# A change to a kernel

A Trainium2 kernel in raw Bass. Each change is traced through the code before it is run; then its result is given, and at the end why.

## The inputs

From the reference program:

~~~python
kernel_name = 'mk_adj_resnorm_d2_adj_r2_10c3be'
~~~

The reference program's inputs, by name, type and shape:

~~~text
x: float32 [128, 64, 384]
adj: float32 [128, 64, 64]
L0_gnn_Wq: float32 [384, 384]
L0_gnn_bq: float32 [384]
L0_gnn_Wk: float32 [384, 384]
L0_gnn_bk: float32 [384]
L0_gnn_Wv: float32 [384, 384]
L0_gnn_bv: float32 [384]
L0_gnn_beta: float32 []
L1_gnn_Wl: float32 [2, 384, 384]
L1_gnn_bl: float32 [2, 384]
L1_gnn_Ws: float32 [2, 384, 384]
L1_gnn_bs: float32 [2, 384]
L1_gnn_Wr: float32 [2, 384, 384]
L1_gnn_br: float32 [2, 384]
L1_gnn_ln_w: float32 [2, 384]
L1_gnn_ln_b: float32 [2, 384]
~~~

## The kernel

This version passes the check below. Parts that the changes do not touch are left out, as marked.

~~~python
from contextlib import ExitStack
import concourse.bass as bass
from concourse import mybir
F32 = mybir.dt.float32
F32R = mybir.dt.float32r
ALU = mybir.AluOpType
ACT = mybir.ActivationFunctionType
AX_X = mybir.AxisListType.X
B, N, D, H = 128, 64, 384, 12
HD = D // H
P = 128
KC = D // P
GRAPHS = P // N
T = 2
TOK = T * P
UNITS = B * N // TOK
# ... lines 17 to 20 left out
NW = 9
BANK = 512
MW = D + 2
# ... lines 24 to 30 left out
EARLY, MID, LATE, FINAL = 2, 1, 0, -1
LEFT, RIGHT, SELF = 0, 1, 2
W_V, W_Q, W_K, W_LATE = 0, 1, 2, 3
# ... lines 34 to 38 left out
    def unit(self, stage):
        return self.s + stage
# ... lines 41 to 44 left out
    def count(self, stage, per, k):
        value = (self.s + stage) * per + k
        return value if value > 0 else None
# ... lines 48 to 55 left out
def entries(l):
    return slice(0, T + l, 1 + l)
def need(eng, sem, value):
    if value is not None:
        eng.wait_ge(sem, value)
# ... lines 61 to 63 left out
def resnorm_kernel(nc, x, xT, adj, adjT, w, w_qk, cols, bv, vectors, out):
    ctx = ExitStack()
    with ctx:
        def sb(name, shape, dt=F32):
            return ctx.enter_context(nc.sbuf_tensor(name, shape, dt))
        def sem(name):
            return ctx.enter_context(nc.semaphore(name))
        w_hi = sb("w_hi", [P, NW, KC, D], F32R)
        w_lo = sb("w_lo", [P, NW, KC, D], F32R)
        kT = sb("kT", [P, KC, TOK])
        ident = sb("ident", [P, P])
        hlr = sb("hlr", [P, T, 2, MPAD])
        rows = sb("rows", [P, 9, D])
        x_in = sb("x_in", [P, 2, T, D])
        xT_in = sb("xT_in", [P, 2, KC, TOK])
# ... lines 79 to 83 left out
        xT_hi = sb("xT_hi", [P, KC, TOK], F32R)
        xT_lo = sb("xT_lo", [P, KC, TOK], F32R)
        qT = sb("qT", [P, KC, TOK])
# ... lines 87 to 94 left out
        late = sb("late", [P, 9 * D])
        h_self = late[:, 0:2 * D].rearrange("p (t d) -> p t d", t=T)
        c0 = late[:, 2 * D:4 * D].rearrange("p (t d) -> p t d", t=T)
        c1 = [late[:, at:at + 2 * D].rearrange("p (t d) -> p t d", t=T) for at in (4 * D, 7 * D)]
        self_turned = late[:, 6 * D:7 * D]
        x0_hi, x0_lo = (tile[:, :, :, :].rearrange("p t k i -> p (t k i)").rearrange("p (k n) -> p k n", k=KC)
# ... lines 101 to 103 left out
        qk_raw = late[:, 0:2 * KC * D].rearrange("p (m n k c) -> p m n k c", m=KC, n=2, k=KC)
        w_raw = [late[:, r * KC * D:(r + 1) * KC * D].rearrange("p (k d) -> p k d", k=KC)
# ... lines 106 to 130 left out
        bank = [ctx.enter_context(nc.psum_tensor(f"bank{i}", [P, BANK], F32)) for i in range(8)]
        S_BANKS = bank[0:4]
        V_BANKS = [bank[3], bank[0]]
        QK_BANKS = [bank[1], bank[2], bank[2]]
        FIRST_V_BANKS = [[bank[4], bank[5]], [bank[6], bank[7]]]
        FIRST_QK_BANKS = [[bank[1], bank[2], bank[3]], [bank[1], bank[2], bank[5]]]
        FIRST_PT_BANKS = [bank[3], bank[0], bank[4]]
        PT_BANKS = [bank[3], bank[0], bank[1]]
        O_BANKS = [bank[3], bank[0]]
        H_BANKS = [bank[1], bank[2]]
        FIRST_H_BANKS = [bank[5], bank[4]]
        HT_BANKS = [bank[6], bank[7]]
        U_BANK = [bank[5], bank[6]]
        HLR_BANKS = [[bank[4], bank[6], bank[7], bank[5]], [bank[7], bank[4], bank[5], bank[6]]]
        AT_BANK = [bank[4], bank[7]]
        SELF_BANKS = [[bank[6], bank[7]], [bank[4], bank[5]]]
        CTX_BANKS = [[bank[5], bank[4]], [bank[6], bank[7]]]
        LAST = UNITS - 1
        LAST_U_BANK = [bank[5], bank[6]]
        LAST_HLR_BANKS = [[bank[4], bank[0], bank[4], bank[0]], [bank[6], bank[7], bank[6], bank[7]]]
        LAST_AT_BANK = bank[3]
        LAST_TILE_BANKS = [bank[4], bank[5]]
        LAST_SELF_BANKS = [[bank[1], bank[1]], [bank[0], bank[0]]]
        LAST_CTX_BANKS = [[bank[2], bank[3]], [bank[1], bank[3]]]
# ... lines 155 to 161 stand in the diff
        bq_scaled = sem("bq_scaled")
        mask_steps, consts_set, tiles_cleared = sem("mask_steps"), sem("consts_set"), sem("tiles_cleared")
        x_loaded = [sem(f"x_loaded{i}") for i in range(2)]
        xT_loaded = [sem(f"xT_loaded{i}") for i in range(2)]
        adj_loaded = [sem(f"adj_loaded{i}") for i in range(2)]
        adjT_loaded = [sem(f"adjT_loaded{i}") for i in range(2)]
        xhi_ready, xlo_ready = sem("xhi_ready"), sem("xlo_ready")
        qk_psum, qk_ready = sem("qk_psum"), sem("qk_ready")
# ... lines 170 to 184 left out
        hlr_psum, hlr_ready = sem("hlr_psum"), sem("hlr_ready")
# ... lines 186 to 204 left out
            sem(n) for n in ("end_den", "end_stats", "end_aggr", "end_eps", "end_rs"))
        y_eps, y_rs, y_sh = sem("y_eps"), sem("y_rs"), sem("y_sh")
        y_ready, y_stored = sem("y_ready"), [sem(f"y_stored{i}") for i in range(2)]
        def context(unit, l):
            return c0 if l == 0 else c1[unit % 2]
        def v_banks(unit):
# ... lines 211 to 216 stand in the diff
            return FIRST_PT_BANKS[n] if unit == 0 else PT_BANKS[n]
        def u_bank(unit, l):
            return LAST_U_BANK[l] if unit == LAST else U_BANK[l]
        def hlr_bank(unit, l, t, m):
            return (LAST_HLR_BANKS if unit == LAST else HLR_BANKS)[l][2 * t + m]
        def aT_bank(unit, l):
# ... lines 223 to 231 left out
        def _(sp):
            def load_xT(st, ahead):
                need(sp, xlo_ready, st.count(ahead - 2, 1, 1))
                slot = st.slot(ahead)
                sp.dma_start(xT_in[:, slot], xT[st.unit(ahead)]).then_inc(xT_loaded[slot], 16)
            def load_x(st, ahead):
                slot = st.slot(ahead)
                need(sp, x_added, st.count(ahead - 2, 2, 2))
                sp.dma_start(x_in[:, slot], x[st.unit(ahead)]).then_inc(x_loaded[slot], 16)
                load_adj(st.unit(ahead))
            def load_adj(unit):
                slot = unit % 2
                sp.dma_start(adj_in[:, slot], adj[unit]).then_inc(adj_loaded[slot], 16)
                for g in range(GRAPHS):
                    half = slice(g * N, (g + 1) * N)
                    sp.dma_start(adjT_in[half, slot, :, half], adjT[unit, half]).then_inc(adjT_loaded[slot], 16)
            def raw_weight(n):
                if n in (3, 4):
                    sp.wait_ge(wqk_hi_set, 2 * KC)
                    sp.wait_ge(wqk_lo_set, 2 * KC)
                elif n == 5:
                    sp.wait_ge(wv_hi_set, KC)
                    sp.wait_ge(wv_lo_set, KC)
                else:
                    sp.wait_ge(w_hi_set, n - 5)
                    sp.wait_ge(w_lo_set, n - 5)
                sp.dma_start(w_raw[n % RAW], w[n]).then_inc(raw_in[n % RAW], 16)
            def move_v(st, stage):
                need(sp, v_staged, st.count(stage, 2, 2))
                need(sp, o_scaled, st.count(stage - 1, 2, 2))
                for g in range(GRAPHS):
                    for half in range(2):
# ... lines 264 to 272 stand in the diff
            sp.wait_ge(tiles_cleared, 4)
            def begin(st):
                load_adj(0)
                load_xT(st, EARLY + 1)
                sp.dma_start(bv_row, bv.partition_broadcast(P)).then_inc(bv_in, 16)
                raw_weight(3)
                raw_weight(4)
                sp.dma_start(x_in[:, 0], x[0]).then_inc(x_loaded[0], 16)
                raw_weight(5)
            def second(st):
                load_adj(1)
                sp.dma_start(x_in[:, 1], x[1]).then_inc(x_loaded[1], 16)
                move_v(st, MID)
                sp.dma_start(rows[:, 1:9, :].rearrange("p r d -> p (r d)"), vectors.partition_broadcast(P)
                             ).then_inc(rows_in, 16)
# ... lines 288 to 292 left out
            def step(st):
# ... lines 294 to 303 left out
                if st.has(FINAL) and st.unit(FINAL) == LAST:
                    for t in range(T):
                        need(sp, y_ready, st.count(FINAL, 2, t + 1))
                        sp.dma_start(out[LAST][:, t], context(LAST, 1)[:, t]).then_inc(y_stored[LAST % 2], 16)
                elif st.has(FINAL):
                    need(sp, y_ready, st.count(FINAL, 2, 2))
                    sp.dma_start(out[st.unit(FINAL)], context(st.unit(FINAL), 1)).then_inc(y_stored[st.slot(FINAL)], 16)
# ... lines 311 to 313 left out
            for i in range(2):
                sp.wait_ge(y_stored[i], 8 * UNITS + (16 if i == LAST % 2 else 0))
        @block.tensor
        def _(pe):
            def product(o, pairs, first=True, final=True):
                last = len(pairs) - 1
                for n, ((l_hi, l_lo), (r_hi, r_lo)) in enumerate(pairs):
                    nc.tensor.matmul(o, l_hi, r_hi, start=first and n == 0, stop=False)
                    nc.tensor.matmul(o, l_hi, r_lo, start=False, stop=False)
                    done = nc.tensor.matmul(o, l_lo, r_hi, start=False, stop=final and n == last)
                return done
            def weight(n, kc, lo=0, hi=D):
                return w_hi[:, n, kc, lo:hi], w_lo[:, n, kc, lo:hi]
            def x_tiles(unit):
                return (x0_hi, x0_lo) if unit == 0 else (xT_hi, xT_lo)
            def project_v(st, stage):
                unit = st.unit(stage)
                need(pe, xhi_ready, st.count(stage, 1, 1))
                need(pe, xlo_ready, st.count(stage, 1, 1))
# ... lines 333 to 335 left out
                hi, lo = x_tiles(unit)
                for t in range(T):
                    tok = slice(t * P, (t + 1) * P)
                    for kc in range(KC):
                        if unit == 0 and t == 0:
                            pe.wait_ge(wv_hi_set, kc + 1)
                            pe.wait_ge(wv_lo_set, kc + 1)
                        done = product(v_banks(unit)[t][:, 0:D], [((hi[:, kc, tok], lo[:, kc, tok]), weight(W_V, kc))],
                                       first=kc == 0, final=kc == KC - 1)
                    done.then_inc(v_psum, 1)
# ... lines 346 to 353 stand in the diff
                    need(pe, v_staged, st.count(MID, 2, 2))
                if m == 2 and unit >= 2:
                    need(pe, qk_ready, st.count(EARLY, 6, 4))
                for n, wn in enumerate((W_Q, W_K)):
# ... lines 358 to 366 stand in the diff
                if st.unit(stage) >= 2:
                    need(pe, v_staged, st.count(stage, 2, 2))
                if st.unit(stage) >= 2:
                    need(pe, hT_ready, st.count(stage - 1, 5, 2))
                need(pe, o_scaled, st.count(stage - 1, 2, 2))
                need(pe, pT_ready, st.count(stage - 1, 3, 3))
                for t in range(T):
                    for m in range(HC):
                        for g in range(GRAPHS):
                            tok = slice(t * P + g * N, t * P + (g + 1) * N)
                            for r in range(ROWG):
                                part = slice(r * HD, (r + 1) * HD)
                                col = (t * HC + m) * N
                                done = nc.tensor.matmul(S_BANKS[r][g * N:(g + 1) * N, col:col + N],
                                                        qT[part, m, tok], kT[part, m, tok], start=True, stop=True)
                done.then_inc(s_psum, 1)
            def transpose_probs(st):
# ... lines 384 to 387 left out
                elif st.has(EARLY):
                    need(pe, v_staged, st.count(EARLY, 2, 2))
                    need(pe, qk_ready, st.count(EARLY, 6, 2))
                for t in range(T):
                    need(pe, p_ready, st.count(MID, 2, t + 1))
                    for j in range(PAIRS):
                        n = t * PAIRS + j
                        m, r = j // 2, j % 2
                        done = nc.tensor.transpose(pT_bank(unit, n // 4)[:, (n % 4) * P:(n % 4 + 1) * P],
                                                   probs[:, t, m, r].rearrange("p s k -> p (s k)"), ident[:, :])
                        if n % 4 == 3:
                            done.then_inc(pT_psum, 1)
            def attend(st):
                need(pe, v_moved, st.count(MID, 64, 64))
                for t in range(T):
                    need(pe, pT_ready, st.count(MID, 3, 2 + t))
                    o = O_BANKS[t][:, 0:H * VW].rearrange("p (h d) -> p h d", h=H)
                    for j in range(PAIRS):
                        h = ROWG * (j // 2) + j % 2
                        for g in range(GRAPHS):
                            v = v_halves[:, t, g, :].rearrange("p (s j d) -> p s j d", s=2, j=PAIRS)
                            done = nc.tensor.matmul(o[g * N:(g + 1) * N, h:h + 3:2, :],
                                                    pT[:, t * PAIRS + j, g * N:(g + 1) * N],
                                                    v[:, :, j, :], start=True, stop=True)
                    done.then_inc(o_psum, 1)
            def transpose_h(st):
# ... lines 414 to 416 left out
                for t in range(T):
                    need(pe, h0_ready, st.count(MID, 2, t + 1))
                    for kc in range(KC):
                        done = nc.tensor.transpose(h_bank(st.unit(MID), t)[:, kc * P:(kc + 1) * P],
                                                   h0[:, st.h_slot(MID), t, kc * P:(kc + 1) * P], ident[:, :])
                    done.then_inc(hT_psum, 1)
            def transpose_z(st):
                need(pe, self_ready, st.count(LATE, 4, 2))
                need(pe, z_ready, st.count(LATE, 2, 2))
                for kc in range(KC):
                    for t in range(T):
                        at = (kc % 2) * TOK + t * P
                        done = nc.tensor.transpose(HT_BANKS[kc // 2][:, at:at + P],
                                                   c0[:, t, kc * P:(kc + 1) * P], ident[:, :])
                    if kc != 0:
                        done.then_inc(hT_psum, 1)
            def gram(st, l):
                if l == 0:
                    need(pe, self_ready, st.count(LATE, 4, 0))
                for t in range(T):
                    need(pe, hT_ready, st.count(LATE, 5, t + 1 if l == 0 else 5))
                    for kc in range(KC):
                        for g in range(GRAPHS):
                            a = hT[:, t, kc, g * N:(g + 1) * N]
                            done = nc.tensor.matmul(u_bank(st.unit(LATE), l)[g * N:(g + 1) * N, t * N:(t + 1) * N], a, a,
                                                    start=kc == 0, stop=kc == KC - 1)
                done.then_inc(u_psum, 1)
            def project_h(st, l, t, m, dst):
                return product(dst[:, 0:D], [((hT_hi[:, t, kc, :], hT_lo[:, t, kc, :]), weight(W_LATE + 3 * l + m, kc))
                                             for kc in range(KC)])
            def project_side(st, l, t, m):
                if st.unit(LATE) == 0 and t == 0 and m == LEFT:
                    pe.wait_ge(w_hi_set, 2 + 3 * l)
                    pe.wait_ge(w_lo_set, 2 + 3 * l)
# ... lines 451 to 454 left out
                if t == 0 and m == RIGHT or t == 1 and m == LEFT:
# ... lines 456 to 459 left out
            def project_sides(st, l):
                for t in range(T):
                    for m in (LEFT, RIGHT):
                        project_side(st, l, t, m)
            def transpose_e(st, l):
                need(pe, hlr_ready, st.count(LATE, 8, 4 * l + 1))
                for t in range(T):
                    need(pe, e_ready, st.count(LATE, 4, 2 * l + t + 1))
                    done = nc.tensor.transpose(aT_bank(st.unit(LATE), l)[:, t * P:(t + 1) * P],
                                               e_di[:, t].rearrange("p s k -> p (s k)"), ident[:, :])
                done.then_inc(eT_psum, 1)
            def project_self(st, l, t):
                if st.unit(LATE) == 0 and t == 0:
                    pe.wait_ge(w_hi_set, 3 + 3 * l)
                    pe.wait_ge(w_lo_set, 3 + 3 * l)
                need(pe, hlr_ready, st.count(LATE, 8, 4 * l + 2 + t))
                project_h(st, l, t, SELF, SELF_BANKS[l][t]).then_inc(self_psum, 1)
            def mix(st, l):
                need(pe, hlr_ready, st.count(LATE, 8, 4 * l + 4))
                need(pe, aT_ready, st.count(LATE, 2, l + 1))
                for m in (LEFT, RIGHT):
                    for t in range(T):
                        for g in range(GRAPHS):
                            rows_of, o = slice(g * N, (g + 1) * N), turn(t, g)
                            done = nc.tensor.matmul(CTX_BANKS[l][t][o * N:(o + 1) * N, 0:MW], aT[rows_of, t, m, rows_of],
                                                    hlr[rows_of, t, m, 0:MW], start=m == LEFT, stop=m == RIGHT)
                        if m == RIGHT:
                            done.then_inc(ctx_psum, 1)
            pe.wait_ge(mask_steps, 2)
            for n in range(PREWARM):
                nc.tensor.matmul(bank[7][:, 0:P], ident[:, :], ident[:, :], start=True, stop=True)
# ... lines 491 to 505 left out
            def next_to_last(st):
# ... lines 507 to 516 left out
                project_side(st, 1, 0, LEFT)
                project_side(st, 1, 0, RIGHT)
                project_side(st, 1, 1, LEFT)
# ... lines 520 to 536 left out
            def last_left_and_gram(st, t):
# ... lines 538 to 541 left out
                for kc in range(KC):
                    need(pe, z_hi, KC * t + kc + 1)
                    need(pe, z_lo, KC * t + kc + 1)
                    done = product(LAST_HLR_BANKS[1][2 * t + LEFT][:, 0:D],
                                   [((hT_hi[:, t, kc, :], hT_lo[:, t, kc, :]), weight(W_LATE + 3 + LEFT, kc))],
                                   first=kc == 0, final=kc == KC - 1)
                    if kc == 0:
                        last_gram(st, t)
                done.then_inc(hlr_psum, 1)
            def last_gram(st, t):
# ... lines 552 to 554 left out
                for kc in range(KC):
                    for g in range(GRAPHS):
                        a = hT[:, t, kc, g * N:(g + 1) * N]
                        done = nc.tensor.matmul(LAST_TILE_BANKS[t][g * N:(g + 1) * N, 0:N], a, a,
                                                start=kc == 0, stop=kc == KC - 1)
                done.then_inc(tile_u, 1)
# ... lines 561 to 570 left out
            def last_mix(st, l, t):
# ... lines 572 to 580 left out
                for m in (LEFT, RIGHT):
                    for g in range(GRAPHS):
                        rows_of, o = slice(g * N, (g + 1) * N), turn(t, g)
                        done = nc.tensor.matmul(LAST_CTX_BANKS[l][t][o * N:(o + 1) * N, 0:MW], aT[rows_of, t, m, rows_of],
                                                hlr[rows_of, t, m, 0:MW], start=m == LEFT, stop=m == RIGHT)
                done.then_inc(ctx_psum, 1)
            def last_transpose_z(st, t):
                need(pe, z_ready, st.count(LATE, 2, t + 1))
                for kc in range(KC):
                    done = nc.tensor.transpose(LAST_Z_BANKS[t][:, kc * P:(kc + 1) * P],
                                               c0[:, t, kc * P:(kc + 1) * P], ident[:, :])
                done.then_inc(z_psum, 1)
            def last(st):
                gram(st, 0)
                last_side(st, 0, 0, LEFT)
# ... lines 596 to 599 left out
                last_side(st, 0, 1, LEFT)
# ... lines 601 to 615 left out
            def step(st):
                late, mid, early = st.has(LATE), st.has(MID), st.has(EARLY)
# ... lines 618 to 626 left out
                if st.unit(LATE) == LAST:
                    last(st)
# ... lines 629 to 631 left out
                if late:
# ... lines 633 to 638 left out
                if early:
# ... lines 640 to 642 left out
                if late:
# ... lines 644 to 646 left out
                if early:
# ... lines 648 to 650 left out
                if late:
# ... lines 652 to 657 left out
                if late:
                    project_self(st, 1, 1)
                if early:
                    scores(st, EARLY)
                if late:
                    mix(st, 1)
# ... lines 664 to 675 stand in the diff
                    nc.scalar.activation(w_hi[:, W_V, kc], w_raw[RAW_OF[W_V]][:, kc], ACT.Copy).then_inc(wv_hi_set, 1)
            def scale_bq():
                act.wait_ge(cols_in, 16)
                nc.scalar.mul(bq_col, bq_col, SCALE_ATT).then_inc(bq_scaled, 1)
            def split_weight(n):
                act.wait_ge(raw_in[n % RAW], raw_count(n))
                nc.scalar.activation(w_hi[:, n], w_raw[n % RAW], ACT.Copy).then_inc(w_hi_set, 1)
            def split_x(st):
                slot = st.slot(EARLY)
                need(act, xT_loaded[slot], st.dma_count(EARLY))
# ... lines 686 to 703 stand in the diff
                nc.scalar.activation(probs[:, t], probs[:, t], ACT.Exp).then_inc(p_ready, 1)
            def take_pT(st):
                need(act, o_psum, st.count(MID - 1, 2, 2))
                for n in range(3):
                    need(act, pT_psum, st.count(MID, 3, n + 1))
                    nc.scalar.activation(pT[:, 4 * n:4 * n + 4, :].rearrange("p j q -> p (j q)"),
                                         pT_bank(st.unit(MID), n)[:, :], ACT.Copy).then_inc(pT_ready, 1)
            def take_hT(st):
                need(act, u_psum, st.count(MID, 2, 0))
                need(act, hTlo_ready, st.count(MID, 4, 0))
                for t in range(T):
                    need(act, hT_psum, st.count(MID, 4, t + 1))
                    nc.scalar.activation(hT[:, t], h_bank(st.unit(MID), t)[:, 0:D].rearrange("p (k i) -> p k i", k=KC), ACT.Copy
# ... lines 717 to 720 left out
            def split_hT_tile(st, t):
                need(act, hT_ready, st.count(MID, 5, t + 1))
                need(act, self_psum, st.count(MID, 4, t + 1 - 2))
                nc.scalar.activation(hT_hi[:, t], hT[:, t], ACT.Copy).then_inc(hThi_ready, 1)
            def take_zT(st):
                need(act, u_psum, st.count(LATE, 2, 1))
                for kc in range(KC):
                    need(act, hT_psum, st.count(LATE, 4, 3 if kc < 2 else 4))
                    at = (kc % 2) * TOK
                    nc.scalar.activation(hT[:, :, kc, :],
                                         HT_BANKS[kc // 2][:, at:at + TOK].rearrange("p (t i) -> p t i", t=T),
                                         ACT.Relu, bias=b0_col[:, kc:kc + 1], scale=g0_col[:, kc:kc + 1]
                                         ).then_inc(hT_ready, 1)
            def split_zT(st):
# ... lines 735 to 737 left out
                for t in range(T):
                    nc.scalar.activation(hT_hi[:, t], hT[:, t], ACT.Copy).then_inc(hThi_ready, 1)
            def exp_gram(st, l):
                need(act, u_bias_ready, st.count(LATE, 2, l + 1))
                need(act, eT_psum, st.count(LATE, 2, l))
                need(act, dz_ready, st.count(LATE, 2, l))
                for t in range(T):
                    nc.scalar.activation(e_di[:, t], u_bank(st.unit(LATE), l)[:, t * N:(t + 1) * N].unsqueeze(1).to_broadcast([P, 2, N]),
                                         ACT.Exp, bias=u_bias[:, t:t + 1], scale=SCALE_DI,
                                         accum_out=z_di[:, t:t + 1]).then_inc(e_ready, 1)
            def scale_self(st, l):
                if l == 1 and st.unit(LATE) == LAST:
                    act.wait_ge(tile_diag, 1)
                else:
                    need(act, diag_ready, st.count(LATE, 2, l + 1))
                need(act, self_ready, st.count(LATE, 4, 2 * l + 1))
                nc.scalar.activation(h_self[:, 0], h_self[:, 0], ACT.Copy, scale=diag[:, 0:1]).then_inc(self_scaled, 1)
            def scale_turned(st, l):
                need(act, ctx_ready[1 - l], st.count(LATE - 1 + l, 2, 2))
                need(act, self_ready, st.count(LATE, 4, 2 * l + 2))
                if l == 1 and st.unit(LATE) == LAST:
                    act.wait_ge(tile_diag, 2)
                for g in range(GRAPHS):
                    rows_of, o = slice(g * N, (g + 1) * N), turn(1, g)
                    nc.scalar.activation(self_turned[o * N:(o + 1) * N], h_self[rows_of, 1], ACT.Copy,
                                         scale=diag[rows_of, 1:2]).then_inc(self_scaled, 1)
            def normalize(st, stage, tile, rstd, shift, s_shift, ready):
                need(act, s_shift, st.count(stage, 1, 1))
                for t in range(T):
                    nc.scalar.activation(tile(t), tile(t), ACT.Identity, bias=shift[:, t:t + 1],
                                         scale=rstd[:, t:t + 1]).then_inc(ready, 1)
            def normalize_inner(st):
                need(act, ln1_sh, st.count(LATE, 1, 1))
                for t in range(T):
                    nc.scalar.activation(c0[:, t], c0[:, t], ACT.Identity, bias=ln1_shift[:, t:t + 1],
                                         scale=ln1_rstd[:, t:t + 1]).then_inc(z_ready, 1)
            def normalize_final(st):
                c = context(st.unit(FINAL), 1)
                normalize(st, FINAL, lambda t: c[:, t], ln2_rstd, ln2_shift, ln2_sh, y_ready)
# ... lines 777 to 789 stand in the diff
                split_weight(3)
                split_weight(4)
                exp_scores(st, 0)
                exp_scores(st, 1)
                take_pT(st)
                take_qk(st, 0)
                split_weight(5)
                take_qk(st, 1)
                take_qk(st, 2)
# ... lines 799 to 807 stand in the diff
                exp_scores(st, 1)
                scale_self(st, 0)
                scale_turned(st, 0)
                take_pT(st)
                normalize_inner(st)
                take_zT(st)
                split_zT(st)
                exp_gram(st, 1)
# ... lines 816 to 818 left out
                scale_self(st, 1)
                split_hT_tile(st, 1)
                scale_turned(st, 1)
                normalize_final(st)
            def last_z(st, t):
                act.wait_ge(z_sh, t + 1)
                nc.scalar.activation(c0[:, t], c0[:, t], ACT.Identity, bias=ln1_shift[:, t:t + 1],
                                     scale=ln1_rstd[:, t:t + 1]).then_inc(z_ready, 1)
            def last_take_z(st, t):
# ... lines 828 to 831 left out
                for kc in range(KC):
# ... lines 833 to 835 left out
                    nc.scalar.activation(hT_hi[:, t, kc, :], hT[:, t, kc, :], ACT.Copy).then_inc(z_hi, 1)
# ... lines 837 to 843 left out
            def last_normalize(st, t):
                c = context(LAST, 1)
                act.wait_ge(y_sh, t + 1)
                nc.scalar.activation(c[:, t], c[:, t], ACT.Identity, bias=ln2_shift[:, t:t + 1],
                                     scale=ln2_rstd[:, t:t + 1]).then_inc(y_ready, 1)
            def last(st):
                exp_gram(st, 0)
                scale_self(st, 0)
                last_z(st, 0)
                last_take_z(st, 0)
                scale_turned(st, 0)
# ... lines 855 to 857 left out
                scale_self(st, 1)
                last_exp(st, 1)
                normalize_final(st)
                scale_turned(st, 1)
                last_normalize(st, 0)
                last_normalize(st, 1)
            def step(st):
                late, mid, early, final = st.has(LATE), st.has(MID), st.has(EARLY), st.has(FINAL)
# ... lines 866 to 870 left out
                    return
                if st.unit(MID) == UNITS - 1:
                    next_to_last(st)
                    return
                if st.unit(LATE) == LAST:
                    last(st)
# ... lines 877 to 885 stand in the diff
                if mid:
                    exp_scores(st, 0)
                if late:
                    normalize_inner(st)
                if mid:
                    exp_scores(st, 1)
                if early:
                    take_qk(st, 0)
                    take_qk(st, 1)
                if late:
# ... lines 896 to 898 left out
                if late:
                    split_zT(st)
                if early:
                    take_qk(st, 2)
                if late:
                    exp_gram(st, 1)
                if final:
# ... lines 906 to 909 left out
                if late:
                    scale_self(st, 1)
                if mid:
                    split_hT(st)
                if late:
                    scale_turned(st, 1)
# ... lines 916 to 933 stand in the diff
                    dve.wait_ge(wv_hi_set, kc + 1)
                    nc.vector.tensor_tensor(w_lo[:, W_V, kc], w_raw[RAW_OF[W_V]][:, kc], w_hi[:, W_V, kc].bitcast(F32),
                                            ALU.subtract).then_inc(wv_lo_set, 1)
            def split_weight(n):
                dve.wait_ge(w_hi_set, n - 2)
                dve.wait_ge(raw_in[n % RAW], raw_count(n))
                nc.vector.tensor_tensor(w_lo[:, n], w_raw[n % RAW], w_hi[:, n].bitcast(F32),
                                        ALU.subtract).then_inc(w_lo_set, 1)
# ... lines 942 to 974 left out
            def mask_scores(st, lo, hi):
# ... lines 976 to 979 left out
                for r in range(lo, hi):
# ... lines 981 to 1003 left out
            def hT_low_tile(st, t):
                need(dve, hThi_ready, st.count(MID, 4, t + 1))
                nc.vector.tensor_tensor(hT_lo[:, t], hT[:, t], hT_hi[:, t].bitcast(F32), ALU.subtract
# ... lines 1007 to 1010 left out
            def zT_low(st):
                need(dve, hT_ready, st.count(LATE, 5, 5))
                for t in range(T):
                    need(dve, hThi_ready, st.count(LATE, 4, 2 + t + 1))
                    nc.vector.tensor_tensor(hT_lo[:, t], hT[:, t], hT_hi[:, t].bitcast(F32), ALU.subtract
# ... lines 1016 to 1023 left out
            def take_diag(st, l):
# ... lines 1025 to 1027 left out
                nc.vector.tensor_tensor(diag_junk[:, :, :], e_di[:, :, 0, :], adj_diag[:, slot, entries(l)], ALU.mult
                                        ).then_inc(junk_ready, 1)
                need(dve, junk_ready, st.count(LATE, 2, l + 1))
                need(dve, self_scaled, st.count(LATE, 6, 3 * l))
                nc.vector.tensor_reduce(diag[:, :], diag_junk[:, :, :], AX_X, ALU.add).then_inc(diag_ready, 1)
                need(dve, diag_ready, st.count(LATE, 2, l + 1))
                nc.vector.scalar_tensor_tensor(out=dz[:, :], in0=z_di[:, :], scalar=EPS_SUM / 2, in1=diag[:, :],
                                               op0=ALU.mult, op1=ALU.add).then_inc(dz_ready, 1)
            def sides_bias(st, l, t, m):
                need(dve, hlr_psum, st.count(LATE, 8, 4 * l + 2 * t + m + 1))
                need(dve, ctx_psum, st.count(LATE, 4, 2 * l))
                nc.vector.tensor_tensor(hlr[:, t, m, 0:D], hlr_bank(st.unit(LATE), l, t, m)[:, 0:D], bias_row[l][m], ALU.add
                                        ).then_inc(hlr_ready, 1)
            def mask_aT(st, l):
                slot = st.slot(LATE)
                need(dve, ctx_psum, st.count(LATE, 4, 2 * l))
                need(dve, eT_psum, st.count(LATE, 2, l + 1))
                nc.vector.tensor_tensor(aT[:, :, :, :],
                                        aT_bank(st.unit(LATE), l)[:, 0:T * P].rearrange("p (t i) -> p t i", t=T).unsqueeze(2)
                                        .to_broadcast([P, T, 2, P]),
                                        adj_side[:, slot, entries(l)], ALU.mult).then_inc(aT_ready, 1)
            def self_bias_tile(st, l, t):
                need(dve, self_psum, st.count(LATE, 4, 2 * l + t + 1))
                nc.vector.tensor_tensor(h_self[:, t], self_bank(st.unit(LATE), l, t)[:, 0:D], bias_row[l][SELF], ALU.add
                                        ).then_inc(self_ready, 1)
            def self_bias(st, l):
                for t in range(T):
                    self_bias_tile(st, l, t)
            def make_ctx_first(st, stage, l):
                unit = st.unit(stage)
                if l == 1:
# ... lines 1059 to 1065 left out
            def make_ctx_second(st, stage, l):
                unit = st.unit(stage)
                need(dve, ctx_psum, st.count(stage, 4, 2 * l + 2))
                for g in range(GRAPHS):
                    rows_of, o = slice(g * N, (g + 1) * N), turn(1, g)
                    turned = slice(o * N, (o + 1) * N)
# ... lines 1072 to 1093 left out
            def final_center(st, t):
                c = context(st.unit(FINAL), 1)
                nc.vector.scalar_tensor_tensor(out=c[:, t], in0=c[:, t], scalar=ln3_mv[:, t, 0:1],
                                               in1=g1_row, op0=ALU.subtract, op1=ALU.mult).then_inc(f_scaled, 1)
# ... lines 1098 to 1118 left out
                for t in range(T):
                    final_center(st, t)
                for t in range(T):
                    final_scale(st, t)
            def final_sum(st):
                for t in range(T):
# ... lines 1125 to 1132 stand in the diff
                mask_scores(st, 0, 4)
                max_scores(st, 0)
                max_scores(st, 1)
                stage_v(st, MID)
                split_weight(3)
                split_weight(4)
# ... lines 1139 to 1142 left out
                split_weight(5)
                stage_v(st, EARLY)
                hT_low(st)
            def next_to_last(st):
# ... lines 1147 to 1151 left out
                sides_bias(st, 0, 0, LEFT)
# ... lines 1153 to 1155 left out
                sides_bias(st, 0, 1, LEFT)
# ... lines 1157 to 1172 left out
                sides_bias(st, 1, 0, LEFT)
# ... lines 1174 to 1177 left out
                sides_bias(st, 1, 1, LEFT)
# ... lines 1179 to 1206 left out
            def last_low(st, t):
                for kc in range(KC):
                    dve.wait_ge(z_hi, KC * t + kc + 1)
                    nc.vector.tensor_tensor(hT_lo[:, t, kc, :], hT[:, t, kc, :], hT_hi[:, t, kc, :].bitcast(F32),
                                            ALU.subtract).then_inc(z_lo, 1)
# ... lines 1212 to 1245 left out
            def last(st):
# ... lines 1247 to 1250 left out
                sides_bias(st, 0, 0, LEFT)
# ... lines 1252 to 1261 left out
                sides_bias(st, 0, 1, LEFT)
# ... lines 1263 to 1272 left out
                sides_bias(st, 1, 0, LEFT)
# ... lines 1274 to 1284 left out
                sides_bias(st, 1, 1, LEFT)
# ... lines 1286 to 1303 left out
            def step(st):
                late, mid, early, final = st.has(LATE), st.has(MID), st.has(EARLY), st.has(FINAL)
# ... lines 1306 to 1314 left out
                if st.unit(LATE) == LAST:
                    last(st)
                    return
                if st.unit(FINAL) == LAST:
                    return
                if final:
# ... lines 1321 to 1336 stand in the diff
                        split_weight(8)
                    self_bias(st, 0)
                if mid:
                    max_scores(st, 0)
                if late:
                    make_ctx(st, LATE, 0)
# ... lines 1343 to 1345 left out
                if late:
                    shift(st, LATE, ln1_mv, ln1_rstd, ln1_shift, ln1_rs, ln1_sh)
                if early:
                    stage_v(st, EARLY)
                if final:
# ... lines 1351 to 1353 left out
                if early:
                    make_add(st)
                if late:
                    zT_low(st)
                if final:
# ... lines 1359 to 1361 left out
                if late:
                    max_gram(st, 1)
                    sides_bias(st, 1, 0, LEFT)
# ... lines 1365 to 1368 left out
                if late:
                    sides_bias(st, 1, 1, LEFT)
                if mid:
                    shift(st, MID, ln0_mv, ln0_rstd, ln0_shift, ln0_rs, ln0_sh)
                if late:
# ... lines 1374 to 1380 left out
        def _(pool):
# ... lines 1382 to 1400 left out
            def split_x(st):
                need(pool, xhi_ready, st.count(EARLY, 1, 1))
                slot = st.slot(EARLY)
                need(pool, xT_loaded[slot], st.dma_count(EARLY))
                nc.gpsimd.tensor_tensor(xT_lo[:, :, :], xT_in[:, slot], xT_hi[:, :, :].bitcast(F32), ALU.subtract
                                        ).then_inc(xlo_ready, 1)
            def split_adj(st):
# ... lines 1408 to 1415 left out
                nc.gpsimd.affine_select(out=adj_side[:, slot, :, LEFT, :], in_=adjT_in[:, slot], compare_op=ALU.is_gt,
# ... lines 1417 to 1421 left out
            def shift_scores(st, t):
                need(pool, max_ready, st.count(MID, 2, t + 1))
                s = probs[:, t].rearrange("p m r s k -> p (m r s) k")
                nc.gpsimd.tensor_tensor(s, s, row_max[:, t * H:(t + 1) * H].unsqueeze(2).to_broadcast([P, H, N]),
                                        ALU.subtract).then_inc(s_shifted, 1)
# ... lines 1427 to 1449 left out
            def last(st):
# ... lines 1451 to 1459 left out
            def step(st):
                late, mid, early, final = st.has(LATE), st.has(MID), st.has(EARLY), st.has(FINAL)
# ... lines 1462 to 1464 left out
                if st.unit(LATE) == LAST:
                    last(st)
# ... lines 1467 to 1469 left out
                if early and not st.unit(EARLY) == 0:
                    split_x(st)
# ... lines 1472 to 1475 left out
                if late:
# ... lines 1477 to 1479 left out
                if final:
# ... lines 1481 to 1488 left out
def kernel(x, adj, L0_gnn_Wq, L0_gnn_bq, L0_gnn_Wk, L0_gnn_bk, L0_gnn_Wv, L0_gnn_bv, L0_gnn_beta,
# ... lines 1490 to 1503 left out
    arrays = {
        "x": f(x.reshape(UNITS, T, P, D).transpose(0, 2, 1, 3)),
        "xT": f(x.reshape(UNITS, TOK, KC, P).transpose(0, 3, 2, 1)),
# ... lines 1507 to 1509 left out
        "w_qk": f(np.stack([m.reshape(KC, P, KC, P).transpose(2, 1, 0, 3) for m in weights[W_Q:W_K + 1]], axis=2)),
# ... lines 1511 to 1522 left out
~~~

## The check

Each version is built for the chip and then run in the instruction-level simulator with its race detector on. The run must end, and the outputs must be finite and agree with the reference within bounds. A version can fail by a data race, a semaphore race, a deadlock, NaN or inf, wrong values, a read of memory that it has not written, or a refusal by the build. The simulator fills memory that was never written with NaN and refuses most reads of bytes that still belong to an earlier tile.

## Change 1, to the kernel above

~~~diff
--- before.py
+++ after.py
@@ -155,7 +155,10 @@
         LAST_Z_BANKS = [bank[5], bank[2]]
         rows_in, bv_in, cols_in = sem("rows_in"), sem("bv_in"), sem("cols_in")
         wv_hi_set, wv_lo_set = sem("wv_hi_set"), sem("wv_lo_set")
-        qk_raw_in = [sem(f"qk_raw_in{m}") for m in range(KC)]
+        x0_in = [sem(f"x0_in{kc}") for kc in range(KC - 1)]
+        x0_hi_set, x0_lo_set = sem("x0_hi_set"), sem("x0_lo_set")
+        qk_raw_in = [[sem(f"qk_raw_in{m}_{n}") for n in range(2)] for m in range(KC)]
+        q0_psum = sem("q0_psum")
         wqk_hi_set, wqk_lo_set = sem("wqk_hi_set"), sem("wqk_lo_set")
         raw_in = [sem(f"raw_in{r}") for r in range(RAW)]
         w_hi_set, w_lo_set = sem("w_hi_set"), sem("w_lo_set")
@@ -211,6 +214,10 @@
             return FIRST_V_BANKS[unit] if unit < 2 else V_BANKS
         def qk_bank(unit, m):
             return FIRST_QK_BANKS[unit][m] if unit < 2 else QK_BANKS[m]
+        def k_psum(unit, m):
+            if unit == 0 and m == KC - 1:
+                return bank[6][:, 0:TOK]
+            return qk_bank(unit, m)[:, TOK:2 * TOK]
         def h_bank(unit, t):
             return FIRST_H_BANKS[t] if unit == 0 else H_BANKS[t]
         def pT_bank(unit, n):
@@ -264,9 +271,13 @@
                         src = v_stage[g * N:(g + 1) * N, :, half * PAIRS:(half + 1) * PAIRS, :]
                         dst = v_halves[half * N:(half + 1) * N, :, g, half * PAIRS * VW:(half + 1) * PAIRS * VW]
                         sp.dma_start(dst, src.rearrange("p t h d -> p t (h d)")).then_inc(v_moved, 16)
-            sp.dma_start(xT_in[:, 0], xT[0]).then_inc(xT_loaded[0], 16)
+            for kc in range(KC):
+                sp.dma_start(xT_in[:, 0, kc], xT[0, :, kc]).then_inc(x0_in[kc] if kc < KC - 1 else xT_loaded[0], 16)
             for m in range(KC):
-                sp.dma_start(qk_raw[:, m], w_qk[m]).then_inc(qk_raw_in[m], 16)
+                for n in range(2):
+                    if (m, n) == (0, 0):
+                        continue
+                    sp.dma_start(qk_raw[:, m, n], w_qk[m, :, n]).then_inc(qk_raw_in[m][n], 16)
                 if m == 0:
                     sp.dma_start(columns[:, :], cols).then_inc(cols_in, 16)
             sp.dma_start(w_raw[RAW_OF[W_V]], w[W_V]).then_inc(raw_in[RAW_OF[W_V]], 16)
@@ -346,8 +357,9 @@
             def project_qk(st, m):
                 unit = st.unit(EARLY)
                 hi, lo = x_tiles(unit)
-                need(pe, xhi_ready, st.count(EARLY, 1, 1))
-                need(pe, xlo_ready, st.count(EARLY, 1, 1))
+                if unit >= 1:
+                    need(pe, xhi_ready, st.count(EARLY, 1, 1))
+                    need(pe, xlo_ready, st.count(EARLY, 1, 1))
                 if unit == 1:
                     need(pe, s_masked, st.count(MID, 4, 4))
                 if m == 2 and unit == 1:
@@ -358,9 +370,16 @@
                     if unit == 0:
                         pe.wait_ge(wqk_hi_set, 2 * m + n + 1)
                         pe.wait_ge(wqk_lo_set, 2 * m + n + 1)
-                    done = product(qk_bank(unit, m)[:, n * TOK:(n + 1) * TOK],
-                                   [(weight(wn, kc, m * P, (m + 1) * P), (hi[:, kc, :], lo[:, kc, :]))
-                                    for kc in range(KC)])
+                    o = qk_bank(unit, m)[:, 0:TOK] if n == 0 else k_psum(unit, m)
+                    for kc in range(KC):
+                        if unit == 0 and m == 0 and n == 0:
+                            last = kc == KC - 1
+                            pe.wait_ge(xhi_ready if last else x0_hi_set, 1 if last else kc + 1)
+                            pe.wait_ge(xlo_ready if last else x0_lo_set, 1 if last else kc + 1)
+                        done = product(o, [(weight(wn, kc, m * P, (m + 1) * P), (hi[:, kc, :], lo[:, kc, :]))],
+                                       first=kc == 0, final=kc == KC - 1)
+                    if unit == 0 and m == KC - 1 and n == 0:
+                        done.then_inc(q0_psum, 1)
                 done.then_inc(qk_psum, 1)
             def scores(st, stage):
                 need(pe, qk_ready, st.count(stage, 6, 6))
@@ -664,12 +683,14 @@
             steps(step)
         @block.scalar
         def _(act):
-            def split_qk_weights():
-                for m in range(KC):
-                    part = slice(m * P, (m + 1) * P)
-                    act.wait_ge(qk_raw_in[m], 16)
-                    for i, n in enumerate((W_Q, W_K)):
-                        nc.scalar.activation(w_hi[:, n, :, part], qk_raw[:, m, i], ACT.Copy).then_inc(wqk_hi_set, 1)
+            def split_x0(kc):
+                act.wait_ge(x0_in[kc] if kc < KC - 1 else xT_loaded[0], 16)
+                nc.scalar.activation(x0_hi[:, kc], xT_in[:, 0, kc], ACT.Copy
+                                     ).then_inc(x0_hi_set if kc < KC - 1 else xhi_ready, 1)
+            def split_qk_weight(m, i):
+                part = slice(m * P, (m + 1) * P)
+                act.wait_ge(qk_raw_in[m][i], 16)
+                nc.scalar.activation(w_hi[:, (W_Q, W_K)[i], :, part], qk_raw[:, m, i], ACT.Copy).then_inc(wqk_hi_set, 1)
             def split_v_weight():
                 act.wait_ge(raw_in[RAW_OF[W_V]], 16)
                 for kc in range(KC):
@@ -686,18 +707,21 @@
                 if st.unit(EARLY) >= 2:
                     need(act, qk_psum, st.count(EARLY - 1, 3, 3))
                     need(act, v_psum, st.count(EARLY - 1, 2, 2))
-                need(act, xlo_ready, st.count(EARLY - 1, 1, 1))
-                hi = x0_hi if st.unit(EARLY) == 0 else xT_hi
-                nc.scalar.activation(hi[:, :, :], xT_in[:, slot], ACT.Copy).then_inc(xhi_ready, 1)
+                    need(act, xlo_ready, st.count(EARLY - 1, 1, 1))
+                nc.scalar.activation(xT_hi[:, :, :], xT_in[:, slot], ACT.Copy).then_inc(xhi_ready, 1)
             def take_qk(st, m):
                 if st.unit(EARLY) == 0 and m == 0:
                     act.wait_ge(bq_scaled, 1)
-                need(act, qk_psum, st.count(EARLY, 3, m + 1))
+                if st.unit(EARLY) == 0 and m == KC - 1:
+                    act.wait_ge(q0_psum, 1)
+                else:
+                    need(act, qk_psum, st.count(EARLY, 3, m + 1))
                 need(act, s_psum, st.count(MID, 1, 1))
                 held = qk_bank(st.unit(EARLY), m)
                 nc.scalar.activation(qT[:, m, :], held[:, 0:TOK], ACT.Identity,
                                      bias=bq_col[:, m:m + 1], scale=SCALE_ATT).then_inc(qk_ready, 1)
-                nc.scalar.activation(kT[:, m, :], held[:, TOK:2 * TOK], ACT.Identity,
+                need(act, qk_psum, st.count(EARLY, 3, m + 1))
+                nc.scalar.activation(kT[:, m, :], k_psum(st.unit(EARLY), m), ACT.Identity,
                                      bias=bk_col[:, m:m + 1]).then_inc(qk_ready, 1)
             def exp_scores(st, t):
                 need(act, s_shifted, st.count(MID, 2, t + 1))
@@ -777,13 +801,21 @@
             def normalize_h(st):
                 slot = st.h_slot(MID)
                 normalize(st, MID, lambda t: h0[:, slot, t], ln0_rstd, ln0_shift, ln0_sh, h0_ready)
+            act.dma_start(qk_raw[:, 0, 0], w_qk[0, :, 0]).then_inc(qk_raw_in[0][0], 16)
             def begin(st):
-                split_x(st)
-                split_qk_weights()
+                split_x0(0)
+                split_qk_weight(0, 0)
+                split_x0(1)
+                split_x0(2)
+                split_qk_weight(0, 1)
                 scale_bq()
+                split_qk_weight(1, 0)
+                split_qk_weight(1, 1)
                 take_qk(st, 0)
+                split_qk_weight(2, 0)
+                split_qk_weight(2, 1)
+                take_qk(st, 1)
                 split_v_weight()
-                take_qk(st, 1)
                 take_qk(st, 2)
             def second(st):
                 split_x(st)
@@ -799,9 +831,6 @@
                 normalize_h(st)
                 take_hT(st)
                 split_hT(st)
-                split_weight(6)
-                split_weight(7)
-                split_weight(8)
             def next_to_last(st):
                 exp_gram(st, 0)
                 exp_scores(st, 0)
@@ -877,9 +906,17 @@
                     return
                 if st.unit(FINAL) == LAST:
                     return
-                if early:
+                if late and st.unit(LATE) == 0:
+                    exp_gram(st, 0)
+                    split_weight(6)
+                    split_weight(7)
                     split_x(st)
-                if late:
+                    split_weight(8)
+                    scale_self(st, 0)
+                    scale_turned(st, 0)
+                elif early:
+                    split_x(st)
+                if late and st.unit(LATE) != 0:
                     exp_gram(st, 0)
                     scale_self(st, 0)
                     scale_turned(st, 0)
@@ -916,18 +953,20 @@
             steps(step)
         @block.vector
         def _(dve):
-            def split_x0():
-                dve.wait_ge(xhi_ready, 1)
-                dve.wait_ge(xT_loaded[0], 16)
-                nc.vector.tensor_tensor(x0_lo, xT_in[:, 0], x0_hi.bitcast(F32), ALU.subtract).then_inc(xlo_ready, 1)
-            def split_qk_weights():
-                for m in range(KC):
-                    part = slice(m * P, (m + 1) * P)
-                    dve.wait_ge(qk_raw_in[m], 16)
-                    for i, n in enumerate((W_Q, W_K)):
-                        dve.wait_ge(wqk_hi_set, 2 * m + i + 1)
-                        nc.vector.tensor_tensor(w_lo[:, n, :, part], qk_raw[:, m, i],
-                                                w_hi[:, n, :, part].bitcast(F32), ALU.subtract).then_inc(wqk_lo_set, 1)
+            def split_x0(kc):
+                dve.wait_ge(x0_in[kc] if kc < KC - 1 else xT_loaded[0], 16)
+                if kc < KC - 1:
+                    dve.wait_ge(x0_hi_set, kc + 1)
+                else:
+                    dve.wait_ge(xhi_ready, 1)
+                nc.vector.tensor_tensor(x0_lo[:, kc], xT_in[:, 0, kc], x0_hi[:, kc].bitcast(F32), ALU.subtract
+                                        ).then_inc(x0_lo_set if kc < KC - 1 else xlo_ready, 1)
+            def split_qk_weight(m, i):
+                n, part = (W_Q, W_K)[i], slice(m * P, (m + 1) * P)
+                dve.wait_ge(qk_raw_in[m][i], 16)
+                dve.wait_ge(wqk_hi_set, 2 * m + i + 1)
+                nc.vector.tensor_tensor(w_lo[:, n, :, part], qk_raw[:, m, i],
+                                        w_hi[:, n, :, part].bitcast(F32), ALU.subtract).then_inc(wqk_lo_set, 1)
             def split_v_weight():
                 dve.wait_ge(raw_in[RAW_OF[W_V]], 16)
                 for kc in range(KC):
@@ -1125,8 +1164,12 @@
                     final_add(st, t)
                 final_stats(st)
             def begin(st):
-                split_x0()
-                split_qk_weights()
+                split_x0(0)
+                split_qk_weight(0, 0)
+                split_x0(1)
+                split_x0(2)
+                for m, i in ((0, 1), (1, 0), (1, 1), (2, 0), (2, 1)):
+                    split_qk_weight(m, i)
                 split_v_weight()
                 make_add(st)
             def second(st):
@@ -1321,16 +1364,17 @@
                     make_ctx(st, FINAL, 1)
                 if late:
                     max_gram(st, 0)
-                if st.unit(LATE) == 0:
-                    split_weight(6)
-                    split_weight(7)
                 if mid:
                     mask_scores(st, 0, 4)
                 if late:
                     sides_bias(st, 0, 0, LEFT)
                     take_diag(st, 0)
                     sides_bias(st, 0, 0, RIGHT)
+                    if st.unit(LATE) == 0:
+                        split_weight(6)
                     sides_bias(st, 0, 1, LEFT)
+                    if st.unit(LATE) == 0:
+                        split_weight(7)
                     sides_bias(st, 0, 1, RIGHT)
                     mask_aT(st, 0)
                     if st.unit(LATE) == 0:
~~~

### Trace

1. Hunks in order:
   - Semaphores: adds `x0_in[2]`, `x0_hi_set`, `x0_lo_set`, `q0_psum`, and makes `qk_raw_in` six instead of three.
   - `k_psum`: K of unit 0, m=2 moves to `bank[6][:, 0:256]`.
   - SP: xT[0] in three DMAs; w_qk in halves, with (0,0) left out.
   - PE `project_qk`: x waits per kc for unit 0, product per kc, `q0_psum`.
   - ACT: `split_x0(kc)`, `split_qk_weight(m, i)`; `split_x` waits on `xlo_ready` only from unit 2; `take_qk` has separate Q and K waits; (0,0) is loaded from the ACT queue; `begin` is reordered.
   - ACT: splits of weights 6, 7, 8 leave `second` for the step with LATE unit 0.
   - DVE: matching chunked splits; splits 6 and 7 move later in that step.

2. Semaphores. The net addition is 2+2+3+1 = 8. The Trainium skill gives 256 per core. The printed names come in groups far smaller than that, though the full total has left-out lines.

3. DMA shapes. `xT_in` is [P,2,KC,TOK] and the host xT is (UNITS,P,KC,TOK), so `xT_in[:, 0, kc]` and `xT[0, :, kc]` are both [128,256]. The host w_qk stacks [m,p,k,c] at axis 2, giving [m,p,n,k,c]; `w_qk[m, :, n]` is [128,3,128], as is `qk_raw[:, m, n]`. SP skips only (0,0), and ACT supplies it with 16 on `qk_raw_in[0][0]`. Each of the six semaphores gets one DMA and a wait of 16, so no partial completion can fill another's count. `xT_loaded[0]` still receives 16 for unit 0, so unit 2's wait count is unchanged. ACT and SP are both HWDGE issuers, and nothing is cast (F32 to F32).

4. Is `late` free when ACT loads into it at once? SP already loads the same `qk_raw` range before its `sp.wait_ge(tiles_cleared, 4)`. The (0,0) part is columns 0:384, disjoint from the other parts and from `w_raw[2]` at 2304:3456.

5. x chunks of unit 0. ACT runs hi(0), weight(0,0), hi(1), hi(2); DVE runs lo in the same order. PE: kc=0 waits `x0_hi_set` 1 and `x0_lo_set` 1; kc=1 waits 2 and 2; kc=2 waits `xhi_ready` 1 and `xlo_ready` 1. Later m and n follow on the same PE stream. The final lo signal comes after the earlier DVE chunks, and DVE is strict FIFO. SP's reload of `xT_in` slot 0 for unit 2 waits `xlo_ready` 1, which follows all three DVE reads and, through DVE's waits, all three ACT reads.

6. Weight counts. ACT increments `wqk_hi_set` in order (0,0)=1, (0,1)=2, (1,0)=3, (1,1)=4, (2,0)=5, (2,1)=6. DVE waits 2m+i+1 and walks the same order. PE waits 2m+n+1. All match; `raw_weight(3)` still waits 6 on both before overwriting `qk_raw`.

7. Accumulation. The old `product` took three kc pairs; the new calls use `first=kc == 0`, `final=kc == KC - 1`. The start flag falls only on the first matmul of kc=0, stop on the last of kc=2, with the same order and operands. K's start in the shared bank for m=0 and 1 clears bits only after Q is finished, so data stay. The local name `last` in `project_qk` shadows nothing it uses.

8. `take_qk` of unit 0, m=2. ACT reads Q in bank 3 after `q0_psum` 1 while PE may be writing K. Is that a bank conflict? K goes to bank 6, so the banks differ. ACT then waits `qk_psum` 3 before reading bank 6. For other m the Q wait is still `qk_psum` m+1, so a shared bank is not read during K.

9. Who writes bank 6 next? Prewarm uses bank 7; V of unit 0 uses banks 4 and 5. V of unit 1 uses bank 6, and `project_v` waits `xhi_ready` count (1)*1+1 = 2. That second increment is ACT's `split_x` in `second`, after `take_qk(st, 2)` in `begin`. ACT is strict FIFO, so the bank 6 read has finished. The reuse is ordered.

10. The removed `xlo_ready` wait for unit 1. Does ACT overwrite `xT_hi` too early? Unit 0 uses `x0_hi`, a view of other tiles, so unit 1 is the first write. A second question is the semaphore: DVE makes increment 1 of `xlo_ready`, Pool makes increment 2. Could Pool come first? Pool waits `xhi_ready` 2, which follows ACT `take_qk(2)`, which waits `qk_psum` 3, which follows PE's wait `xlo_ready` 1. Only DVE's increment can meet that, so the order holds transitively.

11. ACT `begin` order. `take_qk(0)` waits `qk_psum` 1; PE needs weights (0,0) and (0,1), both already issued. `take_qk(1)` needs count 4, issued. It now precedes `split_v_weight`. PE's `begin` is in left-out lines: only V before `project_qk` 1 would close a cycle, and nothing printed shows that. `take_qk(2)` follows the V split, so V before or after m=2 works.

12. Late splits. SP's `raw_weight(6..8)` wait `w_hi_set` and `w_lo_set` 1, 2, 3, all met by splits 3 to 5 in `second`. ACT in the LATE-0 step: `exp_gram(0)`, 6, 7, `split_x`, 8, `scale_self`, `scale_turned`. DVE: `max_gram(0)`, masks, side bias, `take_diag`, side bias, 6, side bias, 7, side bias, `mask_aT`, 8, `self_bias`. DVE waits 4, 5, 6 on `w_hi_set`. PE's l=0 sides need only 2, self 3; l=1 needs 5 and 6, later. `exp_gram(0)` for unit 0 waits only `u_bias_ready` 1, the others being None. It needs PE's gram and DVE's first late work, neither seen waiting on unit 2's x; the first PE `if late` stands before `if early`, although its body is left out.

13. Overlaps in `late`. `w_raw[0]` covers 0:1152 (`h_self`, part of `c0`), `w_raw[1]` 1152:2304, `w_raw[2]` 2304:3456 (`self_turned`, `c1[1]`). `self_bias` and `make_ctx` are after DVE's splits 6, 7 and 8, each of which waited for ACT's. ACT's `scale_turned` waits `self_ready` 2, produced after DVE's split 8. No raw weight is overwritten before its readers finish.

14. `split_x` for unit 2 moved behind `exp_gram` and splits 6 and 7. Pool may wait at `xhi_ready` 3 meanwhile, but ACT reaches `split_x` needing only PE's gram, DVE's `max_gram`, DMAs and earlier counts. The branches cover every step once: unit 0 in the first, others through `elif early` and `st.unit(LATE) != 0`.

15. Forecast: the riskiest new access is PE's K product into bank 6 against V of unit 1, closed by `need(pe, xhi_ready, st.count(stage, 1, 1))` at 2. The remaining doubt is the hidden PE order in `begin` and the first step. A pass is expected.

Verdict before the run: it passes the check (chance of passing: 87 in 100).

### Result

The version failed with a data race.

~~~text
RaceCondition: Single-core race (core 0)
READ(rows) without proper synchronization with prior op WRITE(rows) that updates rows_in to 16, but this READ only waited on rows_in >= 0. The prior op is SDMA packets on HWDGE queue of SP (qSPDynamicHW) engines 0,1,2,3,4,5,6,7,8,9,10,11,12,13,14,15 (#27 on engine 0).
Prior Instruction I-87 :  SP DMACopy out=[dt.float32@rows_set+384:[[3456, 128], [1, 3072]]] in=[dt.float32@in_vectors_set:[[0, 128], [1, 3072]]] queue=qSPDynamicHW mode=Copy oob_is_err=True cce_op=AluOpType.bypass single_packet=False ant_dge_precooked=True  update:S[rows_in]+=16
Current Instruction I-16045 : DVE TensorTensor wait:S[hlr_psum]>=1 out=[dt.float32@hlr_set:[[1664, 128], [1, 384]]] in=[dt.float32@bank4_set:[[512, 128], [1, 384]], dt.float32@rows_set+384:[[3456, 128], [1, 384]]] op=AluOpType.add  update:S[hlr_ready]++1
~~~

## Trying a fix

The message says DVE I-16045, waiting only `hlr_psum` 1, reads `rows` at +384 with no wait covering SP's vectors DMA, whose completion raises `rows_in` to 16. Bank 4 and `hlr` identify `sides_bias(st, 0, 0, LEFT)` of unit 0. Before the change, DVE's `split_weight(6)`, which waits `w_hi_set` 4 and `raw_in`, stood before that call. Weight 6 was likely loaded after the vectors on the SP queue; its increments are strongly ordered writes, so that wait also covered `rows`. The hunk moving split 6 behind the RIGHT bias removed this accidental cover. The repair must make DVE wait for the vectors before their first read. One explicit `rows_in` wait there keeps both moved splits and, through DVE order, covers the later `sides_bias` and `self_bias` reads of the printed step.

~~~diff
--- before.py
+++ after.py
@@ -1368,4 +1368,6 @@
                     mask_scores(st, 0, 4)
                 if late:
+                    if st.unit(LATE) == 0:
+                        dve.wait_ge(rows_in, 16)
                     sides_bias(st, 0, 0, LEFT)
                     take_diag(st, 0)
~~~

The vectors DMA gives `rows_in` its only printed 16, so a wait of 16 covers the whole transfer before the bias reads. SP issues it in `second` after `move_v`, which needs DVE's earlier V staging and nothing from the LATE step, so no cycle is seen. The moved splits may have covered another access in left-out ACT, DVE or Pool lines; that hidden second race is the main risk, and a pass remains likely. Chance of passing: 85 in 100.

The patched version failed with a data race.

~~~text
RaceCondition: Single-core race (core 0)
WRITE(late) without proper synchronization with prior op READ(late) which is DVE instruction #53, but this WRITE is only synchronized with DVE instructions through #52.
Prior Instruction I-16058 : DVE TensorTensor wait:S[raw_in0]>=32 out=[dt.float32r@w_lo_set+6912:[[10368, 128], [1, 1152]]] in=[dt.float32@late_set:[[3456, 128], [1, 1152]], dt.float32@w_hi_set+6912:[[10368, 128], [1, 1152]]] op=AluOpType.subtract  update:S[w_lo_set]++1
Current Instruction I-16072 : DVE TensorTensor wait:S[self_psum]>=1 out=[dt.float32@late_set:[[3456, 128], [1, 384]]] in=[dt.float32@bank6_set:[[512, 128], [1, 384]], dt.float32@rows_set+1152:[[3456, 128], [1, 384]]] op=AluOpType.add  update:S[self_ready]++1
~~~

### A second try, on top of the first

The run shows the `rows` race is gone: DVE passed I-16045, and another fault it hid now shows. I-16058 is DVE's `split_weight(6)`, instruction #53, reading `w_raw[0]`, columns 0:1152 of `late`. I-16072 is the first write of `self_bias`, to `h_self[:, 0]`, columns 0:384. Its `self_psum` 1 comes from `project_self`, which waits `hlr_ready` 2, the RIGHT bias of tile 0, evidently #52. The change put split 6 just behind that bias, so program order alone separates read and write. Trace step 13 took that order as enough. Splits 3 to 8 raise `w_lo_set` to 6; waiting for 6 before `self_bias` proves that the reads of splits 6, 7 and 8 are over, covering the same slip for `c0`, `c1` and `self_turned`.

~~~diff
--- before.py
+++ after.py
@@ -1382,4 +1382,5 @@
                     if st.unit(LATE) == 0:
                         split_weight(8)
+                        dve.wait_ge(w_lo_set, 6)
                     self_bias(st, 0)
                 if mid:
~~~

All six increments of `w_lo_set` are issued by DVE before this wait, so it ends once split 8 completes and leaves no uncounted increment. It needs nothing from PE or ACT beyond what those splits already waited for, so it adds no cycle. Both aliases written next, `h_self` and then `c0`, become ordered after the reads. What remains is some further left-out access that the moved splits used to order. Chance of passing: 85 in 100.

The patched version passed the check.

The pass confirms both waits together: 16 on `rows_in`, 6 on `w_lo_set`; the patched version was not run on a chip. The patch cures both faults and keeps the moved splits. For the `h_self` write 4 would do; 6 also holds it behind splits 7 and 8. The second try's "the same slip for `c0`, `c1` and `self_turned`" goes too far. The `mix` that makes the values for `c0` waits `hlr_ready` 4 and `aT_ready` 1, both raised by DVE after splits 6 and 7, and ACT writes `self_turned` only after `self_ready` 2, raised after split 8. The first try's placing of weight 6's load, "likely loaded after the vectors", rests on left-out lines.

## Why change 1 failed

The first rule is the Trainium skill's, on its DMA page: an SDMA engine's semaphore increment lands only after every earlier write from that engine. Before the change, the `raw_in` wait of split 6 could therefore stand in for `rows_in`, if weight 6 was loaded after the vectors and also used all 16 engines.

The second rule is the one that the check applies in its second message: DVE's issue order alone does not order a later write after an earlier read of the same bytes, so the alias needs a semaphore chain. The Trainium skill's VectorE page asks for a semaphore in the related case of a read after a write on the same engine. Before the change, splits 6 and 7 preceded the side biases, and the chain `hlr_ready` to `self_psum` carried their completion back to DVE. Split 8 reads other columns of `late` than `h_self`.

On a chip nothing printed orders the landing before the read, so stale bias values are possible, though the DMA may usually land in time (not run).

The trace in hindsight. Step 12 stopped short. It listed DVE's new order, "side bias, `take_diag`, side bias, 6", and checked the moved split's `w_hi_set` counts and PE's needs. It did not list what the moved `dve.wait_ge(raw_in[n % RAW], raw_count(n))` had been protecting for the instructions it used to precede.

`sides_bias` has a second operand, `bias_row[l][m]`, a DMA-filled row that the trace did not follow to its writer. Its printed body has only `hlr_psum` and `ctx_psum` waits, while the loading DMA signals `rows_in`. Comparing the two would have shown that the read relied on an earlier wait in DVE's stream.

Step 13 found the right overlap, `w_raw[0]` with `h_self`, but took "after DVE's splits 6, 7 and 8" as proof that the reads were over. Following `self_psum` 1 back to `hlr_ready` 2 would have shown that the chain stops just before split 6. Step 15 picked bank 6, which was ordered. The recounted numbers of steps 2, 5, 6, 9 and 12 hold.

To carry over. When a block containing a DMA-semaphore wait moves later on an engine, check every instruction it used to precede for DMA-filled operands with no wait of their own, since a wait on a later DMA that uses all the SDMA engines of an earlier one may have been covering the earlier one. Check also each later write over the moved block's inputs: it needs a semaphore chain that starts at or after the block or, on the same engine, an explicit drain between them, not program order alone.
